# Two transformer layers with gated linear attention, differential attention and routed experts

A Trainium2 kernel in Tile, and a series of changes to it. Each change is traced through the code, then its result is given.

The kernel keeps the residual rows in `xres` tiles and runs two layers over them: gated linear attention, a top-2 routed expert block, differential attention, and a dense expert mixture. In `Layer1Attention.steps` one software-pipelined loop runs `maxima` for head group `n1` and, `LAG` = 22 steps behind it, `numerators` for group `n2`; TensorE writes scores into `pp`, VectorE reduces the maxima, and ScalarE takes the exponentials into `e` tiles. `values_of` multiplies those tiles with the values into the one `po` bank, and the list `due` spreads transposes and `project` stages over later steps through the one-buffer `pm` tag `m`. Tile derives every semaphore from the order of the code and the tiles each line touches; a tile's slot returns when its last reader has finished.

## The inputs

The reference program's inputs, by name, type and shape:

~~~text
L0_attn_x: float32 [4, 1024, 256]
L0_attn_Wq: float32 [256, 256]
L0_attn_Wk: float32 [256, 256]
L0_attn_Wv: float32 [256, 512]
L0_attn_Wg: float32 [256, 512]
L0_attn_Wgk1: float32 [256, 16]
L0_attn_Wgk2: float32 [16, 256]
L0_attn_bgk2: float32 [256]
L0_attn_Wo: float32 [512, 256]
L0_attn_rms_w: float32 [128]
L0_ffn_ln_gamma: float32 [256]
L0_ffn_ln_beta: float32 [256]
L0_ffn_router_w: float32 [8, 256]
L0_ffn_gate_up_w: float32 [8, 1536, 256]
L0_ffn_down_w: float32 [8, 256, 768]
L0_ffn_shared_gate_up_w: float32 [512, 256]
L0_ffn_shared_down_w: float32 [256, 256]
L1_attn_Wq: float32 [512, 256]
L1_attn_bq: float32 [512]
L1_attn_Wk: float32 [512, 256]
L1_attn_bk: float32 [512]
L1_attn_Wv: float32 [256, 256]
L1_attn_bv: float32 [256]
L1_attn_Wo: float32 [256, 256]
L1_attn_bo: float32 [256]
L1_attn_head_norm_w: float32 [16, 16]
L1_attn_lq1: float32 [16, 16]
L1_attn_lk1: float32 [16, 16]
L1_attn_lq2: float32 [16, 16]
L1_attn_lk2: float32 [16, 16]
L1_ffn_Wr: float32 [256, 8]
L1_ffn_Wi: float32 [8, 256, 256]
L1_ffn_Wo: float32 [8, 256, 256]
~~~

## The kernel

This version passes the check below. Parts that the changes do not touch are left out, as marked.

~~~python
from contextlib import ExitStack
from itertools import zip_longest
import numpy as np
import concourse.bass as bass
import concourse.tile as tile
from concourse import mybir
from concourse.bass import ts
from concourse.masks import make_causal_mask, make_identity
from concourse._compat import with_exitstack
F32 = mybir.dt.float32
AF = mybir.ActivationFunctionType
ALU = mybir.AluOpType
AX = mybir.AxisListType
PSUM = bass.MemoryType.PSUM
P = 128
D = 256
DC = D // P
S = 1024
NT = S // P
E = 8
GH, GV, CH = 4, 512, 64
GATE_NORM = 16.0
FF = 768
NF = FF // P
AH, HD = 16, 16
LAMBDA_INIT = 0.2
SL = 32
VW = HD + 1
class Ctx:
    def __init__(self, tc, const, xres):
        self.tc, self.nc = tc, tc.nc
        self.const, self.xres = const, xres
def mm(nc, out, pairs):
    for i, (l, r) in enumerate(pairs):
        nc.tensor.matmul(out, lhsT=l, rhs=r, start=i == 0, stop=i == len(pairs) - 1)
def rsqrt(c, pool, src, mult, eps, n, tag):
    nc = c.nc
    ve = pool.tile([P, n], F32, tag=tag + "_v", name=tag + "_v")
    nc.vector.tensor_scalar(ve, src, mult, eps, ALU.mult, ALU.add)
    rs = pool.tile([P, n], F32, tag=tag + "_r", name=tag + "_r")
    nc.gpsimd.tensor_tensor(rs, ve, c.neghalf[:, 0:1].to_broadcast([P, n]), ALU.pow)
    return rs
def layernorm(c, pool, out, src, eps=1e-5):
    nc = c.nc
    st = pool.tile([P, 6], F32, tag="ln_st", name="ln_st")
    nc.vector.bn_stats(st, src)
    mv = pool.tile([P, 2], F32, tag="ln_mv", name="ln_mv")
    nc.vector.bn_aggr(mv, st)
    rs = rsqrt(c, pool, mv[:, 1:2], 1.0, eps, 1, "ln")
    nc.vector.tensor_scalar(out, src, mv[:, 0:1], rs, ALU.subtract, ALU.mult)
def bc(ap, axis, n):
    a = ap.unsqueeze(axis)
    shape = list(a.shape)
    shape[axis] = n
    return a.to_broadcast(shape)
def top2(c, pool, logits, n):
    nc = c.nc
    def new(shape, name):
        return pool.tile(shape, F32, tag=name, name=name)
# ... lines 60 to 69 left out
    nc.vector.tensor_tensor(pr, p, bc(r, 2, E), ALU.mult)
    def first(src, k):
        v = new([P, n], f"t_v{k}")
        nc.vector.tensor_reduce(v, src, AX.X, ALU.max)
        eq = new([P, n, E], f"t_eq{k}")
        nc.vector.tensor_tensor(eq, src, bc(v, 2, E), ALU.is_equal)
        rk = new([P, n, E], f"t_rk{k}")
        nc.vector.tensor_tensor(rk, eq, bc(c.rev, 1, n), ALU.mult)
        b = new([P, n], f"t_b{k}")
        nc.vector.tensor_reduce(b, rk, AX.X, ALU.max)
        oh = new([P, n, E], f"t_oh{k}")
        nc.vector.tensor_tensor(oh, rk, bc(b, 2, E), ALU.is_equal)
        return v, oh
# ... lines 83 to 87 left out
def layer0_attention(c, B, x, xT, wq, wk, wv, wg, wgk1, wgk2a, wo, rms_w, router):
    tc, nc, ident = c.tc, c.nc, c.ident
    NG = 4
    GT = NG * P
    with ExitStack() as es:
        wp = es.enter_context(tc.tile_pool(name="a0_w", bufs=1))
        io = es.enter_context(tc.tile_pool(name="a0_io", bufs=2))
        gp = es.enter_context(tc.tile_pool(name="a0_g", bufs=2))
        sp = es.enter_context(tc.tile_pool(name="a0_s", bufs=2))
        st = es.enter_context(tc.tile_pool(name="a0_st", bufs=4))
        ps = es.enter_context(tc.tile_pool(name="a0_ps", bufs=2, space=PSUM))
        ps1 = es.enter_context(tc.tile_pool(name="a0_ps1", bufs=1, space=PSUM))
        def weight(src, n, name):
            w = wp.tile([P, DC, n], F32, name=name, tag=name)
            nc.sync.dma_start(w, src.rearrange("(c p) f -> p c f", p=P))
            return w
        wg_s = weight(wg, GV, "wg_s")
        wgk1_s = weight(wgk1, 16, "wgk1_s")
        wgk2_s = wp.tile([17, D], F32)
# ... lines 107 to 110 left out
        wo_s = wp.tile([P, GH, D], F32)
        nc.sync.dma_start(wo_s, wo.rearrange("(h p) f -> p h f", p=P))
        rw = wp.tile([P, 1], F32)
        nc.sync.dma_start(rw, rms_w.rearrange("(p o) -> p o", o=1))
        nc.vector.tensor_scalar(wo_s, wo_s, rw, None, ALU.mult)
        tri = wp.tile([P, P], F32)
# ... lines 117 to 121 left out
        suf = wp.tile([P, P], F32)
# ... lines 123 to 128 left out
        for i in range(2):
            g1 = wp.tile([17, GT], F32, tag=f"g1_{i}", name=f"g1_{i}")
            nc.vector.memset(g1, 1.0)
            g1s.append(g1)
            a = wp.tile([P, 2, 2, P], F32, tag=f"asb_{i}", name=f"asb_{i}")
            nc.gpsimd.memset(a, 0.0)
            asbs.append(a)
        for i in range(4):
            s = wp.tile([P, 2, 2 * P], F32, tag=f"S_{i}", name=f"S_{i}")
# ... lines 138 to 140 left out
        zeros = wp.tile([P, 2 * D], F32)
        nc.gpsimd.memset(zeros, 0.0)
        NBL = S // GT
        def blank(k):
            n = E * B * S // (2 * P)
            for i in range(k * n // NBL, (k + 1) * n // NBL):
                nc.sync.dma_start(router.rows[ts(i, 2 * P), :].rearrange("(p r) d -> p (r d)", p=P), zeros)
        ahead = iter(())
        for grp in range(B * S // GT):
# ... lines 150 to 157 left out
            xTt = io.tile([P, DC, GT], F32)
# ... lines 159 to 161 left out
            def rows(out, w, n0, n, tt):
                mm(nc, out, [(xTt[:, d, ts(tt, P)], w[:, d, n0 : n0 + n]) for d in range(DC)])
            def cols(out, w, n0, n):
                mm(nc, out, [(w[:, d, n0 : n0 + n], xTt[:, d, :]) for d in range(DC)])
            gate = gp.tile([P, NG, GV], F32)
            for tt in range(NG):
                gps = ps.tile([P, GV], F32, tag="proj", name="gps")
# ... lines 169 to 171 left out
            g1p = ps.tile([16, GT], F32, tag="proj", name="g1p")
            cols(g1p, wgk1_s, 0, 16)
            nc.vector.tensor_copy(g1[0:16, :], g1p)
            g = gp.tile([P, NG, D], F32, bufs=1)
            for h in range(2):
                zp = ps.tile([P, 2, D], F32, tag="proj", name="zp")
                for j in range(2):
                    mm(nc, zp[:, j, :], [(g1[:, ts(2 * h + j, P)], wgk2_s)])
                az = sp.tile([P, 2, D], F32, tag="e", name="az", bufs=3)
# ... lines 181 to 186 left out
            qg = gp.tile([P, 2, GT], F32)
            kd = gp.tile([P, 2, GT], F32)
            eb = gp.tile([P, 2, GT], F32)
            for pr in range(2):
                bp = ps1.tile([P, NG, P], F32, tag="bp", name="bp")
# ... lines 192 to 195 left out
                enb = sp.tile([P, GT], F32, tag="e", name="enb", bufs=3)
                nc.scalar.activation(enb, bf, AF.Exp, scale=-1.0)
                qp = ps.tile([P, GT], F32, tag="proj", name="qp")
# ... lines 199 to 202 left out
                kp = ps.tile([P, GT], F32, tag="proj", name="kp")
                cols(kp, wk_s, pr * P, P)
                nc.vector.tensor_tensor(kd[:, pr, :], kp, enb, ALU.mult)
            kg = gp.tile([P, NG, D], F32)
            for h in range(2):
                rp = ps1.tile([P, 2, D], F32, tag="bp", name="rp")
                for j in range(2):
                    mm(nc, rp[:, j, :], [(suf, g[:, 2 * h + j, :])])
                er = sp.tile([P, 2, D], F32, tag="e", name="er", bufs=3)
                nc.scalar.activation(er, rp, AF.Exp)
                krp = ps.tile([P, 2, D], F32, tag="proj", name="krp")
# ... lines 214 to 216 left out
            v = gp.tile([P, NG, GV], F32)
            for tt in range(NG):
                vp = ps.tile([P, GV], F32, tag="proj", name="vp")
                rows(vp, wv_s, 0, GV, tt)
                nc.scalar.copy(v[:, tt, :], vp)
            for tt in range(NG):
                asb = asbs[ai]
                ai = (ai + 1) % 2
                atp = ps1.tile([P, 2, 4, P], F32, tag="atp", name="atp")
# ... lines 226 to 237 left out
                for ch in range(2):
                    cs = slice(CH * ch, CH * ch + CH)
                    kvp = ps1.tile([P, 2, 2 * P], F32, tag="kvp", name="kvp")
# ... lines 241 to 254 left out
                op = ps1.tile([P, GV], F32, tag="op", name="op")
# ... lines 256 to 270 left out
                sq = sp.tile([P, GH, P], F32, bufs=1)
                nc.scalar.activation(sq, op.rearrange("p (h f) -> p h f", h=GH), AF.Square)
                ss = st.tile([P, GH], F32)
                nc.vector.tensor_reduce(ss, sq, AX.X, ALU.add)
                rs = rsqrt(c, st, ss, 1.0 / P, 1e-5, GH, "rms")
                og = sp.tile([P, GH, P], F32)
# ... lines 277 to 281 left out
                tp = ps1.tile([P, GH, P], F32, tag="tp", name="tp")
                for h in range(GH):
                    nc.tensor.transpose(tp[:, h, :], og[:, h, :], ident)
                ogT = sp.tile([P, GH, P], F32)
                nc.scalar.copy(ogT, tp)
                yp = ps1.tile([P, D], F32, tag="tp", name="yp")
# ... lines 288 to 295 left out
def transposed(c, ps, tag, src):
    tp = ps.tile([P, DC, P], F32, tag=tag, name="tp")
    for d in range(DC):
        c.nc.tensor.transpose(tp[:, d, :], src[:, ts(d, P)], c.ident)
    return tp
class Router:
    def __init__(self, c, es, B, gamma, beta, rwT, sguT, sdT):
        tc, nc = c.tc, c.nc
        T = B * S
        TT = T // P
        U32 = mybir.dt.uint32
        kp = es.enter_context(tc.tile_pool(name="r0_k", bufs=1))
        st = es.enter_context(tc.tile_pool(name="r0_st", bufs=4))
        self.es2 = ExitStack()
        wp = self.es2.enter_context(tc.tile_pool(name="r0_w", bufs=1, side="right"))
        sp = self.es2.enter_context(tc.tile_pool(name="r0_s", bufs=1, side="right"))
        xp = self.es2.enter_context(tc.tile_pool(name="r0_x", bufs=1, side="right"))
        rows = self.rows = tc.dram_tile([E * T, D], F32, name="rows")
        gb = wp.tile([P, 2, DC], F32)
        nc.sync.dma_start(gb[:, 0, :], gamma.rearrange("(c p) -> p c", p=P), allow_slow_non_contiguous=True)
        nc.sync.dma_start(gb[:, 1, :], beta.rearrange("(c p) -> p c", p=P), allow_slow_non_contiguous=True)
        rw = wp.tile([P, DC, E], F32)
        nc.sync.dma_start(rw, rwT.rearrange("(c p) e -> p c e", p=P))
        w1s = xp.tile([P, DC, 2 * D], F32)
        nc.sync.dma_start(w1s, sguT.rearrange("(c p) f -> p c f", p=P))
        w2s = xp.tile([P, DC, D], F32)
        nc.sync.dma_start(w2s, sdT.rearrange("(c p) f -> p c f", p=P))
        both = wp.tile([P, 2, P], F32)
# ... lines 324 to 328 left out
        iEW = wp.tile([P, E], F32)
        nc.gpsimd.iota(iEW, pattern=[[T, E]], base=0, channel_multiplier=0, allow_small_or_imprecise_dtypes=True)
        ohs = wp.tile([P, 2, TT, E], F32)
        gates = kp.tile([P, 2, TT], F32)
        at = wp.tile([P, 2, TT], F32)
        free = wp.tile([P, TT + 1, E], F32)
        nc.vector.tensor_copy(free[:, 0, :], iEW)
        nTs, sent = {}, []
        HB = 512
        def shared(b, h, pg, pu, py):
            nT = nTs.pop((b, h))
            hT = xp.tile([P, DC, HB], F32, tag="hs", name="hs")
            for f in range(DC):
                gps = pg[0].tile([P, HB], F32, tag=pg[1], name="gps")
                mm(nc, gps, [(w1s[:, d, ts(f, P)], nT[:, d, :]) for d in range(DC)])
                ups = pu[0].tile([P, HB], F32, tag=pu[1], name="ups")
                mm(nc, ups, [(w1s[:, d, ts(DC + f, P)], nT[:, d, :]) for d in range(DC)])
                sg = xp.tile([P, HB], F32, tag="sg", name="sg")
# ... lines 347 to 349 left out
            for i in range(HB // P):
                acc = c.xres[b * NT + h * (HB // P) + i]
                yp = py[0].tile([P, D], F32, tag=py[1], name="yp")
# ... lines 353 to 355 left out
        def route(b, py, pg, pu):
            lg = sp.tile([P, NT, E], F32, tag="lgs", name="lgs")
            xns = []
            for i in range(NT):
                h, k = divmod(i, HB // P)
                if k == 0:
                    n = (2 * b + h) % 4
                    nT = nTs[b, h] = xp.tile([P, DC, HB], F32, tag=f"nT{n}", name=f"nT{n}")
                xn = xp.tile([P, D], F32, tag=f"xn{i}", name=f"xn{i}")
# ... lines 365 to 374 left out
                lp = py[0].tile([P, E], F32, tag=py[1], name="lg")
# ... lines 376 to 385 left out
            d2 = sp.tile([P, NT], F32)
            nc.vector.tensor_tensor(d2, v2, v1, ALU.subtract)
            nc.scalar.activation(d2, d2, AF.Exp)
            g1 = sp.tile([P, NT], F32)
# ... lines 390 to 392 left out
            oh = sp.tile([P, NT, E], F32)
            nc.vector.tensor_tensor(oh, oh1, oh2, ALU.add)
            nt = py[0].tile([P, 2, NT, E], F32, tag=py[1], name="nt")
# ... lines 396 to 399 left out
            row = sp.tile([P, NT, E], F32)
            nc.vector.tensor_tensor(row, nt[:, 0], free[:, bs, :], ALU.add)
            for k, o in enumerate((oh1, oh2)):
                r = sp.tile([P, NT, E], F32, tag=f"r{k}", name=f"r{k}")
                nc.vector.tensor_tensor(r, row, o, ALU.mult)
                nc.vector.tensor_reduce(at[:, k, bs], r, AX.X, ALU.add)
            ri = sp.tile([P, 2, NT], U32)
# ... lines 407 to 419 left out
def layer0_ffn(c, es0, B, r, wpk):
    tc, nc = c.tc, c.nc
    T = B * S
    TT = T // P
    RB = 256
    NB = 2 * T // RB + E - 1
    NJ = RB // P
# ... lines 427 to 429 left out
    yp0 = es0.enter_context(tc.tile_pool(name="f0_yt", bufs=3, reuse_waits="tile"))
    ohs, gates, at, free, iEW, gb, rows = r.ohs, r.gates, r.at, r.free, r.iEW, r.gb, r.rows
    with ExitStack() as es:
        wp = es.enter_context(tc.tile_pool(name="f0_w", bufs=1, reuse_waits="tile"))
        ep = es.enter_context(tc.tile_pool(name="f0_e", bufs=2, reuse_waits="tile"))
        sp = es.enter_context(tc.tile_pool(name="f0_s", bufs=3, reuse_waits="tile"))
        pt = es.enter_context(tc.tile_pool(name="f0_pt", bufs=2, space=PSUM, reuse_waits="tile"))
        pg = es.enter_context(tc.tile_pool(name="f0_pg", bufs=2, space=PSUM, reuse_waits="tile"))
        pu = es.enter_context(tc.tile_pool(name="f0_pu", bufs=2, space=PSUM, reuse_waits="tile"))
        py = es.enter_context(tc.tile_pool(name="f0_py", bufs=2, space=PSUM, reuse_waits="tile"))
        outs = tc.dram_tile([NB * RB, D], F32, name="f0_outs")
        def count(shape, pattern, base, mult):
            k = wp.tile(shape, F32, name=f"n{len(consts)}", tag=f"n{len(consts)}")
            nc.gpsimd.iota(k, pattern=pattern, base=base, channel_multiplier=mult, allow_small_or_imprecise_dtypes=True)
            consts.append(k)
            return k
# ... lines 446 to 458 left out
        more = wp.tile([P, E, T // RB], F32)
        n = wp.tile([P, E], F32)
        nc.vector.tensor_tensor(n, free[:, TT, :], iEW, ALU.subtract)
        nc.vector.tensor_tensor(more, bc(n, 2, T // RB), bc(iRB, 1, E), ALU.is_gt)
        first = wp.tile([P, E + 1], F32)
        nc.vector.memset(first, 0.0)
        nb = wp.tile([P, E], F32)
# ... lines 466 to 468 left out
        of = wp.tile([P, NB, E], F32)
        lt = wp.tile([P, NB, E], F32)
# ... lines 471 to 473 left out
        def pick(v, name):
            nc.vector.tensor_tensor(lt, of, bc(v, 1, NB), ALU.mult)
            r = wp.tile([P, NB], F32, tag=name, name=name)
            nc.vector.tensor_reduce(r, lt, AX.X, ALU.add)
            return r
        ex = pick(iE, "ex")
        wi = wp.tile([P, NB], U32)
        nc.vector.tensor_scalar(ex, ex, float(P), iP, ALU.mult, ALU.add)
        nc.vector.tensor_copy(wi, ex)
        off = wp.tile([P, E], F32)
        nc.vector.scalar_tensor_tensor(off, first[:, 0:E], -float(RB), iEW, ALU.mult, ALU.add)
        end = wp.tile([P, E], F32)
# ... lines 486 to 489 left out
        xf = wp.tile([P, NB, NJ], F32)
        nc.vector.tensor_tensor(xf, bc(start, 2, NJ), bc(iJ, 1, NB), ALU.add)
        nc.vector.tensor_tensor(xf, xf, bc(last, 2, NJ), ALU.min)
        xi = wp.tile([P, NB, NJ], U32)
# ... lines 494 to 496 left out
        of2 = wp.tile([P, 2, TT, E], F32)
        for k in range(2):
            nc.vector.tensor_tensor(of2[:, k], ohs[:, k], bc(off, 1, TT), ALU.mult)
        less = wp.tile([P, 2, TT], F32)
        nc.vector.tensor_reduce(less, of2, AX.X, ALU.add)
        nc.vector.tensor_tensor(less, at, less, ALU.subtract)
        yi = r.kp.tile([P, 2, TT], U32, name="yi", tag="yi")
        nc.vector.tensor_copy(yi, less)
        def rows_of(i):
            w = ep.tile([P, W1 + NF * D], F32, tag="w", name="w")
            nc.gpsimd.indirect_dma_start(w, None, wpk, bass.IndirectOffsetOnAxis(ap=wi[:, i : i + 1], axis=0))
            tp = pt.tile([P, DC, NJ, P], F32, tag="t", name="tx")
            for j in range(NJ):
                x = sp.tile([P, D], F32, tag="xg", name="xg", bufs=4)
# ... lines 511 to 515 left out
            nT = sp.tile([P, DC, RB], F32, tag="nTb", name="nTb", bufs=2)
# ... lines 517 to 523 left out
        for i in range(NB):
            w1, w2, nT = ahead
            hT = sp.tile([P, NF, RB], F32, tag="hT", name="hT", bufs=2)
            for f in range(0, NF, 2):
                gps = pg.tile([P, 2, RB], F32, tag="g", name="gpb")
                ups = pu.tile([P, 2, RB], F32, tag="u", name="upb")
# ... lines 530 to 533 left out
                sg = sp.tile([P, 2, RB], F32, tag="sg", name="sgb")
# ... lines 535 to 538 left out
            yp = py.tile([P, NJ, D], F32, tag="y", name="ypb")
            for j in range(NJ):
                mm(nc, yp[:, j, :], [(hT[:, f, ts(j, P)], w2[:, f, :]) for f in range(NF)])
            y = sp.tile([P, NJ, D], F32, tag="yb", name="yb")
            nc.scalar.copy(y, yp)
            nc.sync.dma_start(outs[ts(i, RB), :].rearrange("(j p) d -> p j d", p=P), y)
    def combine(t, after=None):
        acc = c.xres[t]
        for k in range(2):
            y = yp0.tile([P, D], F32, tag="yt", name="yt")
# ... lines 549 to 551 left out
            if after is not None:
                tc.add_manual_dep(
# ... lines 554 to 559 left out
class Layer1Attention:
    UH = AH // 2
    NG = UH // 2
    NS = 2 * UH
    QC = 512
    NQ = QC // P
    STEPS = 20
    LAG = STEPS + 2
    def __init__(self, c, es, wqkT, bqk, wvT, bv, woT, bo, hnw, lqk, trig):
        tc, nc, ident = c.tc, c.nc, c.ident
        UH, NS = self.UH, self.NS
        BIG = 3.0e38
        wp = es.enter_context(tc.tile_pool(name="a1_w", bufs=1, reuse_waits="tile"))
        wqk_s = wp.tile([P, DC, 2, 512], F32)
        nc.sync.dma_start(wqk_s, wqkT.rearrange("(c p) u f -> p c u f", p=P))
        wv_s = wp.tile([P, DC, D], F32)
        nc.sync.dma_start(wv_s, wvT.rearrange("(c p) f -> p c f", p=P))
        wo_s = wp.tile([P, DC, D], F32)
        nc.sync.dma_start(wo_s, woT.rearrange("(c p) f -> p c f", p=P))
        hw = wp.tile([P, DC], F32)
# ... lines 580 to 584 left out
        bqk_b = wp.tile([P, 2, 512], F32)
        nc.sync.dma_start(bqk_b, bqk.partition_broadcast(P))
        bv_b = wp.tile([P, D], F32)
        nc.sync.dma_start(bv_b, bv.partition_broadcast(P))
        bo_b = wp.tile([P, D], F32)
        nc.sync.dma_start(bo_b, bo.partition_broadcast(P))
        tr = wp.tile([P, NT, 2, 3, 8], F32)
        nc.sync.dma_start(tr, trig.rearrange("(t p) u k f -> p t u k f", p=P))
        lam = wp.tile([P, AH, 2], F32)
        nc.vector.memset(lam, 1.0)
        ls = wp.tile([P, 2, AH], F32)
        with tc.tile_pool(name="a1_l", bufs=1, reuse_waits="tile") as lpool:
            lq = lpool.tile([P, 4, AH, HD], F32)
            nc.sync.dma_start(lq, lqk.partition_broadcast(P))
            lp = lpool.tile([P, 2, AH, HD], F32)
# ... lines 600 to 603 left out
        ld = wp.tile([P, AH], F32)
        nc.vector.tensor_tensor(ld, ls[:, 1, :], ls[:, 0, :], ALU.subtract)
        nc.vector.tensor_scalar(lam[:, :, 1], ld, LAMBDA_INIT, None, ALU.subtract)
        BF = mybir.dt.bfloat16
        maskneg = wp.tile([P, 4, P], BF)
        ident16 = wp.tile([P, P], BF)
        with tc.tile_pool(name="a1_k", bufs=1, reuse_waits="tile") as kp:
            mask32 = kp.tile([P, P], F32)
# ... lines 612 to 615 left out
        for i in range(2):
            w = wp.tile([P, 2, NS, SL], F32, tag=f"qks{i}", name=f"qks{i}")
# ... lines 618 to 620 left out
        for i in range(2):
            va = wp.tile([P, NT, UH * VW + SL - VW], F32, tag=f"va{i}", name=f"va{i}")
            nc.gpsimd.memset(va, 1.0)
            vas.append(va)
            top = wp.tile([P, 4, NT, 8], F32, tag=f"top{i}", name=f"top{i}")
            nc.gpsimd.memset(top, BIG)
# ... lines 627 to 630 left out
    def run(self, c, B, combine):
        tc = c.tc
        with ExitStack() as es:
            self.pp = es.enter_context(tc.tile_pool(name="a1_p", bufs=3, space=PSUM, reuse_waits="tile"))
            self.po = es.enter_context(tc.tile_pool(name="a1_o", bufs=1, space=PSUM, reuse_waits="tile"))
            self.pm = es.enter_context(tc.tile_pool(name="a1_m", bufs=1, space=PSUM, reuse_waits="tile"))
            self.bp = es.enter_context(tc.tile_pool(name="a1_b", bufs=2, reuse_waits="tile"))
            self.sp = es.enter_context(tc.tile_pool(name="a1_s", bufs=2, reuse_waits="tile"))
            self.ee = es.enter_context(tc.tile_pool(name="a1_e", bufs=4, reuse_waits="tile"))
            self.st = es.enter_context(tc.tile_pool(name="a1_st", bufs=4, reuse_waits="tile"))
# ... lines 641 to 644 left out
    def steps(self, c, B, combine):
        tc, nc, ident = c.tc, c.nc, c.ident
        UH, NG, NS, QC, NQ = self.UH, self.NG, self.NS, self.QC, self.NQ
        pp, po, pm, bp, sp, ee, st = self.pp, self.po, self.pm, self.bp, self.sp, self.ee, self.st
        wqk_s, wv_s, wo_s, bqk_b, bv_b, bo_b = self.wqk_s, self.wv_s, self.wo_s, self.bqk_b, self.bv_b, self.bo_b
        tr, lam, maskneg, ident16 = self.tr, self.lam, self.maskneg, self.ident16
        xTs, o, kTs, qTs = {}, {}, {}, {}
        def work(u, name):
            if u == 0:
                return pp.tile([P, 2, QC], F32, tag="sc", name=name)[:, 0, :]
            return pm.tile([P, QC], F32, tag="m", name=name)
        def prepare(u):
            b, hh = divmod(u, 2)
            kT = kTs[u] = bp.tile([P, NG, S], F32, tag="kT", name="kT")
            qT = qTs[u] = bp.tile([P, NG, S], F32, tag="qT", name="qT")
            va = self.vas[u % 2]
            if hh == 0:
                xTs[b] = bp.tile([P, DC, S], F32, tag="xT", name="xT", bufs=1)
            xT = xTs[b]
            def inputs(tp, i):
                v = tp.rearrange("p (d q) -> p d q", d=DC)
                for d in range(DC):
                    nc.tensor.transpose(v[:, d, :], c.xres[b * NT + i][:, ts(d, P)], ident)
                nc.scalar.copy(xT[:, :, ts(i, P)], v)
            def to_slots(out, src):
                tp = work(u, "tps").rearrange("p (g q) -> p g q", g=NG)
                for g in range(NG):
                    nc.tensor.transpose(tp[:, g, :], src[:, 4 * g : 4 * g + 4, :], ident)
                nc.scalar.copy(out, tp)
            def turn(i):
                w = self.qks[i % 2]
                qkp = work(u, "qkp")
                mm(nc, qkp, [(xT[:, d, ts(i, P)], wqk_s[:, d, hh, :]) for d in range(DC)])
                qk = sp.tile([P, 2, NS, 2, 8], F32, tag="qk", name="qk")
                nc.vector.tensor_tensor(qk.rearrange("p u s h f -> p (u s h f)"), qkp, bqk_b[:, hh, :], ALU.add)
                turner = nc.vector if u == 0 else nc.gpsimd
                r2 = sp.tile([P, 2, NS, 2, 8], F32, tag="rot2", name="rot2")
# ... lines 682 to 694 left out
            def values(i):
                m = work(u, "vp")
                vp = m[:, 0 : UH * HD].rearrange("p (h f) -> p h f", f=HD)
                mm(nc, vp, [(xT[:, d, ts(i, P)], wv_s[:, d, ts(hh, P)]) for d in range(DC)])
                nc.vector.tensor_tensor(
                    va[:, i, 0 : UH * VW].rearrange("p (h w) -> p h w", w=VW)[:, :, 0:HD], vp,
                    bv_b[:, ts(hh, P)].rearrange("p (h w) -> p h w", w=HD), ALU.add,
                )
                if hh == 0 and i + 1 < NT:
                    inputs(m[:, UH * HD : UH * HD + D], i + 1)
            if hh == 0:
                inputs(work(u, "tp")[:, 0:D], 0)
                yield
            for i in range(NT + 1):
# ... lines 709 to 717 left out
                if i:
                    to_slots(qT[:, :, ts(i - 1, P)], self.qks[(i - 1) % 2][:, 0])
                    yield
        banks = [([(i, i, i + 1) for i in range(4)], (slice(0, 4), slice(7, 8)), True)]
        banks += [([(i, i, i + 1) for i in range(4, 8)], (slice(4, 8), slice(7, 8)), True)]
        banks += [([(i, 0, 4)], (slice(i, i + 1), slice(0, 4)), False) for i in range(4, 8)]
        banks += [([(2, 0, 2), (6, 4, 6)], (slice(2, 7, 4), slice(4, 6)), False)]
        banks += [([(3, 0, 2), (7, 4, 6)], (slice(3, 8, 4), slice(4, 6)), False)]
        banks += [([(i, i - 1, i) for i in (1, 3, 5, 7)], (slice(1, 8, 2), slice(6, 7)), False)]
        def maxima(n, t):
            u, g = divmod(n, NG)
            kT, qT, top = kTs[u], qTs[u], self.tops[n % 2]
            k, pair = divmod(t, 2)
            parts, (ri, rk), diag = banks[k]
            sc = pp.tile([P, 2, QC], F32, tag="sc", name="sc")
            todo = []
            if diag:
                for half in range(2):
                    nc.tensor.matmul(
                        sc[:, half, :], lhsT=ident16, rhs=maskneg.rearrange("p b k -> p (b k)"),
                        start=True, stop=False,
                    )
            at = 0
            for k, (i, k0, k1) in enumerate(parts):
                w = (k1 - k0) * P
                for half in range(2):
                    s = 2 * pair + half
                    sl = slice(SL * s, SL * s + SL)
                    todo.append(
                        (sc[:, half, at : at + w], qT[sl, g, ts(i, P)], kT[sl, g, k0 * P : k1 * P],
                         not diag, not diag or k == len(parts) - 1)
                    )
                at += w
            def after():
                out = top[:, 2 * pair : 2 * pair + 2, ri, rk]
                nc.vector.tensor_reduce(
                    out, sc.rearrange("p h (a b k) -> p h a b k", a=out.shape[2], k=P), AX.X, ALU.max,
                    negate=True,
                )
            return todo, after
        def least(n):
            u, g = divmod(n, NG)
            nm = st.tile([P, 4, NT], F32, tag="nm", name="nm")
            nc.vector.tensor_reduce(nm, self.tops[n % 2], AX.X, ALU.min)
            def job():
                tp = pm.tile([4 * NT, P], F32, tag="m", name="tpm")
                nc.tensor.transpose(tp, nm.rearrange("p s i -> p (s i)"), ident)
                nmT = st.tile([4 * NT, P], F32, tag="nmT", name="nmT")
                nc.vector.tensor_copy(nmT, tp)
                for s in range(4):
                    r = SL * s + HD
                    nc.sync.dma_start(
                        qTs[u][r : r + 1, g, :].rearrange("o (i q) -> o i q", q=P), nmT[NT * s : NT * s + NT, :]
                    )
            return job
        items = []
        for qc in range(S // QC):
            d0 = qc * NQ
            of = [[(j, 0)] for j in range(d0 + 1)] + [[(d0 + 1, P), (d0 + 3, 3 * P)], [(d0 + 2, 2 * P)]]
            items += [(qc, parts, k == 0, k == len(of) - 1) for k, parts in enumerate(of)]
        assert 2 * len(items) == self.STEPS and 2 * len(banks) == self.STEPS - 2
        es_, oas = {}, {}
        def numerators(n, t):
            u, g = divmod(n, NG)
            kT, qT = kTs[u], qTs[u]
            k, other = divmod(t, 2)
            pair = 1 - other
            qc, parts, _, _ = items[k]
            w = sum(QC - q0 for _, q0 in parts)
            sc = pp.tile([P, 2, QC], F32, tag="sc", name="sa")
            todo = []
            at = 0
            for j, q0 in parts:
                for half in range(2):
                    s = 2 * pair + half
                    sl = slice(SL * s, SL * s + SL)
                    todo.append(
                        (sc[:, half, at : at + QC - q0], kT[sl, g, ts(j, P)],
                         qT[sl, g, qc * QC + q0 : (qc + 1) * QC], True, True)
                    )
                at += QC - q0
            def after():
                e = ee.tile([P, 2, QC], F32, tag="e", name="e")
                nc.scalar.activation(e[:, :, 0:w], sc[:, :, 0:w], AF.Exp)
                at = 0
                for j, q0 in parts:
                    if j >= qc * NQ:
                        nc.gpsimd.affine_select(
                            out=e[:, :, at : at + P], in_=e[:, :, at : at + P],
                            pattern=[[0, 2], [1, P]], compare_op=ALU.is_ge, fill=0.0,
                            base=0, channel_multiplier=-1,
                        )
                    at += QC - q0
                es_[n, k, pair] = e
            return todo, after
        def values_of(n, k):
            u, g = divmod(n, NG)
            b, hh = divmod(u, 2)
            va = self.vas[u % 2]
            qc, parts, first, last = items[k]
            if first:
                oas[0] = po.tile([P, QC], F32, tag="oa", name="oa")
            if hh == 0 and g == 0 and k == 0:
                o[b] = bp.tile([P, NT, AH, HD], F32, tag="o", name="o", bufs=2)
            oa, ob = oas[0], o[b]
            at = 0
            for p, (j, q0) in enumerate(parts):
                for s in range(4):
                    h = 2 * g + s // 2
                    nc.tensor.matmul(
                        oa[SL * s : SL * s + SL, q0:QC],
                        lhsT=va[:, j, h * VW : h * VW + SL], rhs=es_[n, k, s // 2][:, s % 2, at : at + QC - q0],
                        start=first and p == 0, stop=last and p == len(parts) - 1,
                    )
                at += QC - q0
            if not last:
                return None
            ot = sp.tile([P, QC], F32, tag="ot", name="ot")
            nc.scalar.copy(ot, oa)
            def job():
                tp = pm.tile([P, NQ, 4, SL], F32, tag="m", name="tpo")
                for i in range(NQ):
                    nc.tensor.transpose(tp[:, i, :, :], ot[:, ts(i, P)], ident)
                rl = st.tile([P, NQ, 4], F32, tag="rl", name="rl")
                nc.vector.reciprocal(rl, tp[:, :, :, HD])
                h0 = hh * UH + 2 * g
                nc.vector.tensor_tensor(
                    rl, rl, bc(lam[:, h0 : h0 + 2, :].rearrange("p h k -> p (h k)"), 1, NQ), ALU.mult
                )
                on = sp.tile([P, NQ, 4, HD], F32, tag="on", name="on")
                nc.vector.tensor_tensor(on, tp[:, :, :, 0:HD], bc(rl, 3, HD), ALU.mult)
                ov = on.rearrange("p q (h k) f -> p q h k f", k=2)
                nc.gpsimd.tensor_tensor(
                    ob[:, qc * NQ : (qc + 1) * NQ, h0 : h0 + 2, :], ov[:, :, :, 0, :], ov[:, :, :, 1, :], ALU.add
                )
            return job
        def project(b, i, banks, tag):
            t = b * NT + i
            ob = o[b]
            sq = sp.tile([P, AH, HD], F32, tag="sq", name="sq")
            nc.gpsimd.tensor_tensor(sq, ob[:, i], ob[:, i], ALU.mult)
            ss = st.tile([P, AH], F32, tag="ss", name="ss")
            nc.vector.tensor_reduce(ss, sq, AX.X, ALU.add)
            rs = rsqrt(c, st, ss, 1.0 / HD, 1e-6, AH, "hn")
            on = sp.tile([P, AH, HD], F32, tag="onn", name="onn")
            nc.gpsimd.tensor_tensor(on, ob[:, i], bc(rs, 2, HD), ALU.mult)
            xb = sp.tile([P, D], F32, tag="xb", name="xb")
            nc.gpsimd.tensor_tensor(xb, c.xres[t], bo_b, ALU.add)
            yield
            tp = transposed(c, banks, tag, on.rearrange("p h f -> p (h f)"))
            oT = sp.tile([P, DC, P], F32, tag="oT", name="oT")
            nc.scalar.copy(oT, tp)
            yield
            yp = banks.tile([P, D], F32, tag=tag, name="yp")
            mm(nc, yp, [(oT[:, d, :], wo_s[:, d, :]) for d in range(DC)])
            nc.vector.tensor_tensor(xb, yp, xb, ALU.add)
            layernorm(c, st, c.xres[t], xb)
        U, N, STEPS, LAG = 2 * B, 2 * B * NG, self.STEPS, self.LAG
        US = STEPS * NG
        for _ in prepare(0):
            pass
        due, soon = [], []
        prep, left, outs = iter(()), 0, []
        for s in range(N * STEPS + LAG):
            n1, t1 = divmod(s, STEPS)
            n2, t2 = divmod(s - LAG, STEPS)
            first = maxima(n1, t1) if n1 < N and t1 < STEPS - 2 else ([], lambda: None)
            second = numerators(n2, t2) if n2 >= 0 else ([], lambda: None)
            for pieces, after in (first, second):
                for out, l, r, start, stop in pieces:
                    nc.tensor.matmul(out, lhsT=l, rhs=r, start=start, stop=stop)
                after()
# ... lines 890 to 895 left out
            if n1 < N and t1 == STEPS - 2:
                due.insert(0, (s + 1, least(n1)))
            u, k = divmod(s, US)
            if u + 1 < U and k == LAG + 2:
                prep, left = prepare(u + 1), US - k
            if s % (2 * US) == LAG + 4 and s > 2 * US:
                b = s // (2 * US) - 1
                outs = [project(b, i, pm, "m") for i in range(NT)]
            if outs and (s - LAG) % STEPS == 6:
                p = outs.pop(0)
                next(p)
                for d in (6, 12):
                    due.append((s + d, lambda p=p: next(p, None)))
            at = next((i for i, (d, _) in enumerate(due) if d <= s), None)
            if at is not None:
                due.pop(at)[1]()
            elif left:
                next(prep, None)
            left -= left > 0
            if u + 1 < U and k == US - 1:
                for _ in prep:
                    pass
        if soon:
# ... lines 919 to 921 left out
        outs = [project(B - 1, i, pp, "sc") for i in range(NT)]
        for i in range(NT + 1):
            if i < NT:
                next(outs[i])
                next(outs[i])
            if i:
                next(outs[i - 1], None)
def layer1_ffn(c, B, wr, wiT, wo, out):
    tc, nc = c.tc, c.nc
    EC = 2
    with ExitStack() as es:
        wp = es.enter_context(tc.tile_pool(name="f1_w", bufs=1, reuse_waits="tile"))
        lp = es.enter_context(tc.tile_pool(name="f1_l", bufs=2, reuse_waits="tile"))
        sp = es.enter_context(tc.tile_pool(name="f1_s", bufs=3, reuse_waits="tile"))
        st = es.enter_context(tc.tile_pool(name="f1_st", bufs=4, reuse_waits="tile"))
        pt = es.enter_context(tc.tile_pool(name="f1_pt", bufs=2, space=PSUM, reuse_waits="tile"))
        pl = es.enter_context(tc.tile_pool(name="f1_pl", bufs=1, space=PSUM, reuse_waits="tile"))
        py = es.enter_context(tc.tile_pool(name="f1_py", bufs=5, space=PSUM, reuse_waits="tile"))
        rw = wp.tile([P, DC, E], F32)
        nc.sync.dma_start(rw, wr.rearrange("(c p) e -> p c e", p=P))
        ws = [wp.tile([P, DC, EC, D], F32, tag=f"w{i}", name=f"w{i}") for i in range(E // EC)]
        for e in range(E):
            a = lp.tile([P, DC, D], F32, tag="wi", name="wi")
            nc.sync.dma_start(a, wiT[e].rearrange("(c p) f -> p c f", p=P))
            b = lp.tile([P, DC, D], F32, tag="wo", name="wo")
            nc.sync.dma_start(b, wo[e].rearrange("(c p) f -> p c f", p=P))
            wps = py.tile([P, DC, D], F32, tag="yp", name="wps")
# ... lines 949 to 951 left out
        xTs = [wp.tile([P, DC, P], F32, tag=f"xT{t}", name=f"xT{t}") for t in range(B * NT)]
        combs = []
        def route(b):
            lg = pl.tile([P, NT, E], F32, tag="lg", name="lg")
            for i in range(NT):
                t = b * NT + i
                tp = transposed(c, pt, "tp", c.xres[t])
                nc.scalar.copy(xTs[t], tp)
                mm(nc, lg[:, i, :], [(xTs[t][:, d, :], rw[:, d, :]) for d in range(DC)])
                yield
            pr, oh1, oh2, _, _ = top2(c, sp, lg, NT)
            oh = sp.tile([P, NT, E], F32)
            nc.vector.tensor_tensor(oh, oh1, oh2, ALU.add)
            comb = wp.tile([P, NT, E], F32, tag=f"comb{b}", name=f"comb{b}")
            nc.vector.tensor_tensor(comb, pr, oh, ALU.mult)
            combs.append(comb)
        def mix(t):
            acc, comb = c.xres[t], combs[t // NT]
            for j in range(E // EC):
                yp = py.tile([P, EC, D], F32, tag="yp", name="yp")
                mm(nc, yp, [(xTs[t][:, d, :], ws[j][:, d]) for d in range(DC)])
                for k in range(EC):
                    e = j * EC + k
                    nc.vector.scalar_tensor_tensor(
                        acc, yp[:, k, :], comb[:, t % NT, e : e + 1], acc, ALU.mult, ALU.add
                    )
            y = sp.tile([P, D], F32)
# ... lines 979 to 982 left out
        for b in range(B):
            ahead = route(b + 1) if b + 1 < B else iter(())
            for i in range(NT):
                mix(b * NT + i)
                next(ahead, None)
            for _ in ahead:
                pass
@with_exitstack
def kernel_body(ctx, tc, a, out, phases=(0, 1, 2, 3)):
    nc = tc.nc
    T = a["x"].shape[0]
    B = T // S
    const = ctx.enter_context(tc.tile_pool(name="const", bufs=1))
    xpool = ctx.enter_context(tc.tile_pool(name="xres", bufs=1))
    xres = [xpool.tile([P, D], F32, tag=f"x{t}", name=f"x{t}") for t in range(T // P)]
    c = Ctx(tc, const, xres)
    c.ident = const.tile([P, P], F32, name="ident", tag="ident")
    make_identity(nc, c.ident)
    c.neghalf = const.tile([P, 1], F32, name="neghalf", tag="neghalf")
    nc.vector.memset(c.neghalf, -0.5)
    c.rev = const.tile([P, E], F32, name="rev", tag="rev")
# ... lines 1004 to 1011 left out
    else:
        for t in range(T // P):
            nc.sync.dma_start(xres[t], a["x"][ts(t, P), :])
    second = Layer1Attention(
        c, ctx, a["d_wqkT"], a["d_bqk"], a["d_wvT"], a["d_bv"], a["d_woT"], a["d_bo"], a["d_hnw"], a["d_lqk"],
        a["d_trig"],
# ... lines 1018 to 1021 left out
    if 2 in phases:
        second.run(c, B, combine)
    if 3 in phases:
        layer1_ffn(c, B, a["e_wr"], a["e_wiT"], a["e_wo"], out)
# ... lines 1026 to 1028 left out
def rope_table():
    half = HD // 2
    inv = (np.float32(1.0) / np.float32(10000.0) ** (np.arange(half, dtype=np.float32) / np.float32(half)))
    ang = np.arange(S, dtype=np.float32)[:, None] * inv.astype(np.float32)[None, :]
    cos, sin = np.cos(ang), np.sin(ang)
    k = np.stack([cos, -sin, sin], axis=1)
    return np.ascontiguousarray(np.stack([k * np.float32(HD**-0.5), k], axis=1).astype(np.float32))
def experts(gu, dn):
    gu = gu.reshape(E, DC, P, 2 * FF).transpose(0, 2, 1, 3).reshape(E * P, -1)
    dn = dn.reshape(E, NF, P, D).transpose(0, 2, 1, 3).reshape(E * P, -1)
    return np.concatenate([gu, dn], axis=1)
def layouts(i):
    def t(w):
        return np.swapaxes(np.asarray(w), -1, -2)
# ... lines 1043 to 1047 left out
    got = {
# ... lines 1049 to 1054 left out
        "g_wgk1": i["L0_attn_Wgk1"],
        "g_wgk2": np.concatenate([np.asarray(i["L0_attn_Wgk2"]), np.asarray(i["L0_attn_bgk2"])[None, :]]),
        "g_wo": i["L0_attn_Wo"],
        "g_rms": i["L0_attn_rms_w"],
# ... lines 1059 to 1078 left out
def build(arrays, phases=(0, 1, 2, 3)):
    import concourse.bacc as bacc
    nc = bacc.Bacc("TRN2", target_bir_lowering=False, num_devices=1)
    aps = {
        n: nc.dram_tensor(f"in_{n}", v.shape, mybir.dt.from_np(v.dtype), kind="ExternalInput").ap()
        for n, v in arrays.items()
    }
    out = nc.dram_tensor("out_x", arrays["x"].shape, F32, kind="ExternalOutput").ap()
    with tile.TileContext(nc) as tc:
        kernel_body(tc, aps, out, phases)
    return nc
def kernel(**inputs):
    from concourse.bass_utils import run_bass_kernel_spmd
    arrays = layouts(inputs)
    nc = build(arrays)
    r = run_bass_kernel_spmd(nc, [{f"in_{n}": v for n, v in arrays.items()}], core_ids=[0])
    return r.results[0]["out_x"].reshape(np.asarray(inputs["L0_attn_x"]).shape)
~~~

## The check

Each version is built for the chip and then run in the instruction-level simulator with its race detector on. The run must end, and the outputs must be finite and agree with the reference within bounds. A version can fail by a data race (a PSUM bank conflict among them), a semaphore race, a deadlock, NaN or inf, wrong values, a read of memory that it has not written, or a refusal by the build. The simulator fills memory that was never written with NaN and refuses most reads of bytes that still belong to an earlier tile. Tile gives a tile its slot at its first write; tiles of one tag take their slots in the order in which the code first writes them, while other ready work may be reordered; a deadlock over slots is found when the kernel is built.

## Change 1, to the kernel above

~~~diff
--- before.py
+++ after.py
@@ -808,7 +808,7 @@
                             base=0, channel_multiplier=-1,
                         )
                     at += QC - q0
-                es_[n, k, pair] = e
+                es_[pair] = e
             return todo, after
         def values_of(n, k):
             u, g = divmod(n, NG)
@@ -826,7 +826,7 @@
                     h = 2 * g + s // 2
                     nc.tensor.matmul(
                         oa[SL * s : SL * s + SL, q0:QC],
-                        lhsT=va[:, j, h * VW : h * VW + SL], rhs=es_[n, k, s // 2][:, s % 2, at : at + QC - q0],
+                        lhsT=va[:, j, h * VW : h * VW + SL], rhs=es_[s // 2][:, s % 2, at : at + QC - q0],
                         start=first and p == 0, stop=last and p == len(parts) - 1,
                     )
                 at += QC - q0
@@ -883,10 +883,13 @@
             n2, t2 = divmod(s - LAG, STEPS)
             first = maxima(n1, t1) if n1 < N and t1 < STEPS - 2 else ([], lambda: None)
             second = numerators(n2, t2) if n2 >= 0 else ([], lambda: None)
-            for pieces, after in (first, second):
-                for out, l, r, start, stop in pieces:
-                    nc.tensor.matmul(out, lhsT=l, rhs=r, start=start, stop=stop)
-                after()
+            for pieces in zip_longest(first[0], second[0]):
+                for piece in pieces:
+                    if piece is not None:
+                        out, l, r, start, stop = piece
+                        nc.tensor.matmul(out, lhsT=l, rhs=r, start=start, stop=stop)
+            first[1]()
+            second[1]()
             if soon:
                 job = values_of(*soon.pop())
                 if job:
~~~

The change keys `es_` by `pair` alone instead of by `(n, k, pair)`, and issues the matmuls of `maxima` and `numerators` alternately, with both `after` calls following them. Two things are to be checked: whether `sc` and `sa` can both hold slots of the `pp` tag `sc` while their matmuls alternate, and whether `es_[s // 2]` still names item `k`'s own `e` tile when `values_of(n, k)` reads it.

`pp` has `bufs=3` for tag `sc`, and a `[P, 2, QC]` F32 tile is 4096 bytes, two banks. `sc` is first written before `sa`. `tensor_reduce` releases the one, `nc.scalar.activation` the other, and neither waits for the other's slot. Two of three slots are open in a step, so this place holds.

`numerators` takes `pair = 1 - other`: step t2 = 2k stores pair 1 of item k, and t2 = 2k + 1 stores pair 0. The pop from `soon` stands after both `after` calls, and `if soon:` is tested again after the last step, t2 = 19. So `values_of(n, k)` runs one step after t2 = 2k + 1, when t2 = 2k + 2 has already put item k + 1's tile into `es_[1]`.

For k = 0 both tiles are 512 wide and the product is silently wrong. For k = 1, part `(1, P)` reads 384 columns of `es_[1]`, now item 2's tile with w = 256. `activation` wrote only `e[:, :, 0:w]`, so columns 256 to 383 still belong to an earlier `e` tile. That read stops the run before any values are compared.

Verdict: it reads memory that it has not written, or goes out of bounds.

Result: the version read memory that it had not written, or went out of bounds.

~~~text
RuntimeError: Attempt to read data for sbuf tensor e_8569 (id: 1269) accessed memory that's potentially conflicting with
  - e_8474 (line 800, id: 1254)
~~~

## Change 2, to the kernel above

~~~diff
--- before.py
+++ after.py
@@ -868,7 +868,7 @@
             oT = sp.tile([P, DC, P], F32, tag="oT", name="oT")
             nc.scalar.copy(oT, tp)
             yield
-            yp = banks.tile([P, D], F32, tag=tag, name="yp")
+            yp = pm.tile([P, D], F32, tag="m", name="yp")
             mm(nc, yp, [(oT[:, d, :], wo_s[:, d, :]) for d in range(DC)])
             nc.vector.tensor_tensor(xb, yp, xb, ALU.add)
             layernorm(c, st, c.xres[t], xb)
~~~

The change takes the `yp` tile in `project` from `pm` under tag `m` in every call, instead of from the `banks` and `tag` passed in. Two things are to be checked: whether the one buffer of tag `m` is always released by its earlier tile before `yp` is first written, and whether the closing loop over `outs` leaves each `xb` and `oT` its slot in `sp` until its last read.

Tag `m` has one buffer. Calls inside the step loop already pass `pm, "m"`, so only the closing calls differ. Every other tile of the tag is read by the code that wrote it: `tpm` by `nc.vector.tensor_copy(nmT, tp)`, `tpo` by `reciprocal` and the multiply into `on`, the `tp` of `project` by `nc.scalar.copy(oT, tp)`, `qkp`, `vp`, `tps` and the `tp` of `prepare` by their add or copy. In the closing loop `tp` comes from `pp`, so `yp` is alone under `m`. Its last read, `nc.vector.tensor_tensor(xb, yp, xb, ALU.add)`, needs only `yp` and an `xb` already written, so the buffer returns before the next `yp`.

`sp` has `bufs=2`. Pass i issues stages one and two of `outs[i]`, then stage three of `outs[i - 1]`. Tiles i - 1 and i are live together: two `xb`, two `oT`. The tiles of i + 1 are first written in pass i + 1 and wait for those of i - 1. Their last reads, the `mm` into `yp` and the closing `tensor_scalar` of `layernorm`, were issued in pass i and need nothing of tile i + 1. Every wait points backwards through all 8 tiles.

Verdict: it passes the check.

Result: the version passed the check.

## Change 3, on top of change 2

~~~diff
--- before.py
+++ after.py
@@ -883,10 +883,13 @@
             n2, t2 = divmod(s - LAG, STEPS)
             first = maxima(n1, t1) if n1 < N and t1 < STEPS - 2 else ([], lambda: None)
             second = numerators(n2, t2) if n2 >= 0 else ([], lambda: None)
-            for pieces, after in (first, second):
-                for out, l, r, start, stop in pieces:
-                    nc.tensor.matmul(out, lhsT=l, rhs=r, start=start, stop=stop)
-                after()
+            for pieces in zip_longest(first[0], second[0]):
+                for piece in pieces:
+                    if piece is not None:
+                        out, l, r, start, stop = piece
+                        nc.tensor.matmul(out, lhsT=l, rhs=r, start=start, stop=stop)
+            first[1]()
+            second[1]()
             if soon:
                 job = values_of(*soon.pop())
                 if job:
~~~

The change issues the matmuls of `maxima` and `numerators` alternately through `zip_longest`, then calls both `after` functions. Two things are to be checked: whether the `pp` tag `sc` has slots for `sc` and `sa` to be open together without a circular wait, and whether each diagonal accumulation begun on `maskneg` in `sc` keeps its partial sums while matmuls into `sa` come between its pieces.

Tag `sc` has three slots of two banks. A step opens `sc` first and `sa` second; the next step's `sc` can take the third slot, and its `sa` waits for a release by the earlier `tensor_reduce` or `activation`, both issued in their own step. The exponential also needs an `e` slot. An item's two tiles and the first tile of the next are all that await `values_of`, three against `bufs=4`. No wait points at later code, so no circle forms.

On a diagonal, `maxima` itself issues two `maskneg` matmuls with `start=True, stop=False`, each covering the 512 columns of one half, one bank. The eight pieces that follow pass `start` as `not diag`, which is False, at columns 0, 128, 256 and 384. The `sa` pieces do start groups, but in the other slot's banks. The Trainium skill ("PSUM — Partial Sum Buffer") states that a first matmul clears written bits only in the bank holding its own output. The mask's bits therefore stay set and each piece adds to it. The guard `if piece is not None` handles unequal lengths, and `first[1]()` follows the last piece.

Verdict: it passes the check.

Result: the version passed the check.

## Change 4, on top of change 3

~~~diff
--- before.py
+++ after.py
@@ -868,7 +868,7 @@
             oT = sp.tile([P, DC, P], F32, tag="oT", name="oT")
             nc.scalar.copy(oT, tp)
             yield
-            yp = pm.tile([P, D], F32, tag="m", name="yp")
+            yp = banks.tile([P, D], F32, tag=tag, name="yp")
             mm(nc, yp, [(oT[:, d, :], wo_s[:, d, :]) for d in range(DC)])
             nc.vector.tensor_tensor(xb, yp, xb, ALU.add)
             layernorm(c, st, c.xres[t], xb)
~~~

The change returns `yp` in `project` to the `banks` and `tag` arguments, so that the closing calls take it from `pp` under tag `sc`, while the matmuls stay alternated. Two things are to be checked: whether the closing loop's first writes of `tp` and `yp` under tag `sc` can each obtain a slot in code order, and whether the alternating `sc` and `sa` tiles release their slots before those calls need them.

In the closing loop pass i writes `tp` of tile i and then `yp` of tile i - 1, so tag `sc` is first written in the order tp0, tp1, yp0, tp2, yp1, tp3. There are three slots. `nc.scalar.copy(oT, tp)` releases a `tp`, and the add into `xb` releases a `yp`. tp2 needs one release, and the copy of tp0 gives it; yp1 has the copy of tp1; tp3 has the add of yp0. `oT` has two slots: oT2 waits for oT0, whose reader is the `mm` into yp0, issued in pass 1. Each first write waits only for instructions earlier in the code.

Within the steps, `first[1]()` issues the reduction of `sc` and `second[1]()` the exponential of `sa`, in the step that wrote them. `maxima` runs only while `n1 < N`, so the last 22 steps open `sa` alone. The final exponential belongs to t2 = 19 and finds an `e` slot, since at most three of four tiles await `values_of`. All score tiles thus have their release issued ahead of the first closing `tp`.

Verdict: it passes the check.

Result: the version passed the check.

## Change 5, to the kernel above

~~~diff
--- before.py
+++ after.py
@@ -897,7 +897,7 @@
                 due.insert(0, (s + 1, least(n1)))
             u, k = divmod(s, US)
             if u + 1 < U and k == LAG + 2:
-                prep, left = prepare(u + 1), US - k
+                prep = prepare(u + 1)
             if s % (2 * US) == LAG + 4 and s > 2 * US:
                 b = s // (2 * US) - 1
                 outs = [project(b, i, pm, "m") for i in range(NT)]
~~~

The change no longer sets `left` when `prepare(u + 1)` is created, so the generator is advanced only by the loop at `k == US - 1`. Two things are to be checked: whether `kTs[u + 1]`, `qTs[u + 1]` and `vas` are written before the next unit's steps read them, and whether the drained `prepare` can obtain its slots in `bp`, `sp` and `pm` with jobs in `due` still pending.

`US` = 20 * 4 = 80. The generator is created at k = 24, and `left` keeps its initial 0, so `elif left:` never advances it. At k = 79 `for _ in prep:` runs it to its end. `maxima` first reaches unit u + 1 at s = 80(u + 1), the next step, and `numerators` 22 steps later. So `kTs[u + 1]` and `qTs[u + 1]` are entered and their tiles written ahead of every reader in the code, from which Tile takes its dependencies. The `vas` entry was last used by unit u - 1, whose final `values_of` comes at s = 80u + 22.

`kT` and `qT` have `bufs=2`; unit u - 1's last `numerators` step is s = 80u + 21, well before the drain. The single `xT` buffer is replaced only when `hh == 0`, after the previous odd unit's `prepare` was drained. Jobs still in `due` hold `ot`, `nm`, `onn`, `xb` or `oT`, tags apart from `qk` and `rot2`. No unstarted job holds tag `m`, because each job writes and reads its `m` tile itself, and each `m` tile of `prepare` is freed by its own add or copy.

Verdict: it passes the check.

Result: the version passed the check.

## Change 6, on top of change 3

~~~diff
--- before.py
+++ after.py
@@ -808,7 +808,7 @@
                             base=0, channel_multiplier=-1,
                         )
                     at += QC - q0
-                es_[n, k, pair] = e
+                es_[pair] = e
             return todo, after
         def values_of(n, k):
             u, g = divmod(n, NG)
@@ -826,7 +826,7 @@
                     h = 2 * g + s // 2
                     nc.tensor.matmul(
                         oa[SL * s : SL * s + SL, q0:QC],
-                        lhsT=va[:, j, h * VW : h * VW + SL], rhs=es_[n, k, s // 2][:, s % 2, at : at + QC - q0],
+                        lhsT=va[:, j, h * VW : h * VW + SL], rhs=es_[s // 2][:, s % 2, at : at + QC - q0],
                         start=first and p == 0, stop=last and p == len(parts) - 1,
                     )
                 at += QC - q0
@@ -851,7 +851,7 @@
                     ob[:, qc * NQ : (qc + 1) * NQ, h0 : h0 + 2, :], ov[:, :, :, 0, :], ov[:, :, :, 1, :], ALU.add
                 )
             return job
-        def project(b, i, banks, tag):
+        def project(b, i):
             t = b * NT + i
             ob = o[b]
             sq = sp.tile([P, AH, HD], F32, tag="sq", name="sq")
@@ -864,7 +864,7 @@
             xb = sp.tile([P, D], F32, tag="xb", name="xb")
             nc.gpsimd.tensor_tensor(xb, c.xres[t], bo_b, ALU.add)
             yield
-            tp = transposed(c, banks, tag, on.rearrange("p h f -> p (h f)"))
+            tp = transposed(c, pm, "m", on.rearrange("p h f -> p (h f)"))
             oT = sp.tile([P, DC, P], F32, tag="oT", name="oT")
             nc.scalar.copy(oT, tp)
             yield
@@ -903,7 +903,7 @@
                 prep, left = prepare(u + 1), US - k
             if s % (2 * US) == LAG + 4 and s > 2 * US:
                 b = s // (2 * US) - 1
-                outs = [project(b, i, pm, "m") for i in range(NT)]
+                outs = [project(b, i) for i in range(NT)]
             if outs and (s - LAG) % STEPS == 6:
                 p = outs.pop(0)
                 next(p)
@@ -922,13 +922,10 @@
             due.append((0, values_of(*soon.pop())))
         for _, job in due:
             job()
-        outs = [project(B - 1, i, pp, "sc") for i in range(NT)]
-        for i in range(NT + 1):
-            if i < NT:
-                next(outs[i])
-                next(outs[i])
-            if i:
-                next(outs[i - 1], None)
+        outs = [project(B - 1, i) for i in range(NT)]
+        for _ in range(3):
+            for p in outs:
+                next(p, None)
 def layer1_ffn(c, B, wr, wiT, wo, out):
     tc, nc = c.tc, c.nc
     EC = 2
~~~

The change keys `es_` by `pair` alone, uses `pm` tag `m` throughout `project`, and runs the closing projections one stage at a time across all tiles. Two things are to be checked: whether `values_of` reads item `k`'s own tile from `es_[s // 2]`, and whether the staged order lets `onn`, `xb`, `oT` and tag `m` be released before later projections need their slots.

Step t2 = 2k + 2 stores item k + 1's pair 1 in `es_[1]` before `soon.pop()` hands over item k, since the last item is still popped after the loop. Item 1 would read 384 columns of item 2's tile, of which 256 were written. That is a fault, but one of execution; a deadlock over slots is found earlier, while the kernel is built.

The closing loop issues stage one of all eight projections, then stage two, then stage three. Under tag `m`, `bufs=1`, the order of first writes is tp0 to tp7, then yp0. `oT` has `bufs=2`: oT0 and oT1 take both slots, and each is read only by its stage-three `mm`.

oT2 therefore waits for the `mm` into yp0. yp0 waits its turn behind tp3 to tp7. tp3 waits for the one `m` slot, held by tp2. tp2 is released only by `nc.scalar.copy(oT, tp)` into oT2, and the circle is closed. Behind it, the third `xb` waits for the first, whose last reads are in stage three, and later `onn` tiles wait for transposes that cannot start.

Verdict: it deadlocks.

Result: the version deadlocked.

~~~text
DeadlockException: Deadlock detected!
Tile xb_21751 (needed by I-21752, InstTensorTensor from kernel.py::865) is waiting for a slot of tag 'xb' (without tag= or offset=, a tile's tag is its name) of pool 'a1_s' (bufs=2); all of that tag's slots are held by xb_21727, xb_21739.
Tile tp_22117 (needed by I-22118, InstMatmult from kernel.py::299) is waiting for a slot of tag 'tp' (without tag= or offset=, a tile's tag is its name) of pool 'f1_pt' (bufs=2); all of that tag's slots are held by tp_22105, tp_22111.
Tile tp_21828 (needed by I-21829, InstMatmult from kernel.py::299) is waiting for a slot of tag 'm' of pool 'a1_m' (bufs=1); all of that tag's slots are held by tp_21823.
[cut]
~~~
